# Attention with layer norm, then a gated feed-forward network with layer norm

A Trainium2 kernel in raw Bass, and a series of changes to it. Each change is traced through the code, then its result is given.

The kernel runs attention in 16 steps of 128 queries, grouped into 8 pairs that alternate between the two batches, and then a feed-forward network over 4 tiles of 512 columns; the first tile is woven into the last attention steps. Matmul operands are kept as a rounded float32r part and a remainder, multiplied in three products, and a branch drops the weight-remainder product when all feed-forward weight remainders are zero. The tensor engine fills the eight PSUM banks, the scalar engine computes Exp, Tanh and Gelu and rounds, the vector engine takes row maxima, remainders, gates and statistics, and Pool adds attention residuals, takes further remainders and computes inverse deviations. Three arenas are reused between attention and feed-forward buffers. Order between engines comes only from hand-placed semaphores, some preset with `sem_inc` so that first uses pass.

## The inputs

The reference program's inputs, by name, type and shape:

~~~text
L0_attn_X: float32 [2, 1024, 128]
L0_attn_W_q: float32 [128, 128]
L0_attn_W_k: float32 [128, 128]
L0_attn_W_v: float32 [128, 128]
L0_attn_b_q: float32 [128]
L0_attn_b_k: float32 [128]
L0_attn_b_v: float32 [128]
L0_ffn_w1_w: float32 [512, 128]
L0_ffn_w1_s: float32 [512]
L0_ffn_w2_w: float32 [512, 128]
L0_ffn_w2_s: float32 [512]
L0_ffn_h1_w: float32 [512, 512]
L0_ffn_h1_s: float32 [512]
L0_ffn_h2_w: float32 [512, 512]
L0_ffn_h2_s: float32 [512]
L0_ffn_w3_w: float32 [128, 512]
L0_ffn_w3_s: float32 [128]
~~~

## The kernel

This version passes the check below.

~~~python
from contextlib import ExitStack
import concourse.bass as bass
from concourse import mybir
F32 = mybir.dt.float32
F32R = mybir.dt.float32r
ALU = mybir.AluOpType
ACT = mybir.ActivationFunctionType
AX = mybir.AxisListType
P = 128
B, S, D = 2, 1024, 128
HID = 512
TILE = 512
NT = B * S // TILE
STEPS = B * S // P
PAIRS = STEPS // 2
KB = S // P
HC = HID // P
SCALE = D ** -0.5
EPS = 1e-5
W1, W2, W3, H1, H2 = 0, 1, 2, 3, 3 + HC
WCH = H2 + HC
RAW_SLOTS = 4
BUFS = 2
BQ, BK, S1, S2, HS1, HS2, S3 = 0, 1, 2, 2 + HC, 2 + 2 * HC, 2 + 3 * HC, 2 + 4 * HC
VECS = S3 + 1
def build(nc, xT, x, wqkv, bv, vecs, wffn, eye, out):
    with ExitStack() as ctx:
        def sb(name, shape, dt):
            return ctx.enter_context(nc.sbuf_tensor(name, shape, dt))
        def ps(name, shape):
            return ctx.enter_context(nc.psum_tensor(name, shape, F32))
        def sem(name):
            return ctx.enter_context(nc.semaphore(name))
        arena_a = sb("arena_a", [P, 16384], F32R)
        arena_b = sb("arena_b", [P, 5888], F32R)
        arena_c = sb("arena_c", [P, 6144], F32)
        pt_r = arena_a[:, 0:4096].rearrange("p (a k q) -> p a k q", a=2, k=KB)
        pt_l = arena_a[:, 4096:8192].rearrange("p (a k q) -> p a k q", a=2, k=KB)
        k_r = arena_a[:, 8192:10240]
        k_l = arena_a[:, 10240:12288]
        v_r = arena_a[:, 12288:14336].rearrange("p (n d) -> p n d", d=D)
        v_l = arena_a[:, 14336:16384].rearrange("p (n d) -> p n d", d=D)
        h1_r = arena_a[:, 0:2048].rearrange("p (c n) -> p c n", c=HC)
        h1_l = arena_a[:, 2048:4096].rearrange("p (c n) -> p c n", c=HC)
        h2_r = arena_a[:, 4096:6144].rearrange("p (c n) -> p c n", c=HC)
        h2_l = arena_a[:, 6144:8192].rearrange("p (c n) -> p c n", c=HC)
        xt_r = arena_b[:, 0:2048]
        xt_l = arena_b[:, 2048:4096]
        q_r = arena_b[:, 4096:4608].rearrange("p (a q) -> p a q", a=2)
        q_l = arena_b[:, 4608:5120].rearrange("p (a q) -> p a q", a=2)
        w_r = arena_b[:, 5120:5504].rearrange("p (w d) -> p w d", w=3)
        w_l = arena_b[:, 5504:5888].rearrange("p (w d) -> p w d", w=3)
        xt32 = arena_c[:, 0:2048]
        q32 = arena_c[:, 2048:4096]
        probs = arena_c[:, 4096:6144].rearrange("p (a k) -> p a k", a=2)
        tanh_g = arena_c[:, 0:1024].rearrange("p (a n) -> p a n", a=BUFS)
        u32 = arena_c[:, 1024:2048].rearrange("p (a n) -> p a n", a=BUFS)
        h0_32 = arena_c[:, 2048:3072].rearrange("p (a n) -> p a n", a=BUFS)
        yT = arena_c[:, 3072:3584]
        z = arena_c[:, 3584:4096].rearrange("p (j d) -> p j d", d=D)
        h32 = arena_c[:, 4096:6144].rearrange("p (a n) -> p a n", a=2 * BUFS)
        h0_r = sb("h0_r", [P, HC, TILE], F32R)
        h0_l = sb("h0_l", [P, HC, TILE], F32R)
        xn = sb("xn", [P, STEPS, D], F32)
        oT = sb("oT", [P, 2, 256], F32)
        attn = sb("attn", [P, 2, 2, D], F32)
        raw = sb("raw", [P, RAW_SLOTS, 512], F32)
        wf_r = sb("wf_r", [P, WCH, 512], F32R)
        wf_l = sb("wf_l", [P, WCH, 512], F32R)
        w32 = sb("w32", [P, 3, D], F32)
        bvb = sb("bvb", [P, D], F32)
        vec = sb("vec", [P, VECS], F32)
        bqs = sb("bqs", [P, 1], F32)
        half_s1 = sb("half_s1", [P, HC], F32)
        half_s1s2 = sb("half_s1s2", [P, HC], F32)
        ident = sb("ident", [P, P], F32)
        negmax = sb("negmax", [P, STEPS], F32)
        rowsum = sb("rowsum", [P, STEPS], F32)
        rinv = sb("rinv", [P, STEPS], F32)
        bn6 = sb("bn6", [P, 4, 6], F32)
        mv1 = sb("mv1", [P, STEPS, 2], F32)
        rstd1 = sb("rstd1", [P, STEPS], F32)
        mv2 = sb("mv2", [P, 4, 2], F32)
        rstd2 = sb("rstd2", [P, 4], F32)
        low_abs = sb("low_abs", [P, 512], F32)
        low_sum = sb("low_sum", [P, WCH], F32)
        low_flag = sb("low_flag", [1, 1], mybir.dt.int32)
        ones = sb("ones", [P, 1], F32)
        mhalf = sb("mhalf", [P, 4], F32)
        eps = sb("eps", [P, 4], F32)
        psum = ps("psum", [P, 8 * TILE])
        bank = [psum[:, TILE * i:TILE * (i + 1)] for i in range(8)]
        score = [psum[:, 2 * TILE * i:2 * TILE * (i + 1)] for i in range(2)]
        pt_ps = [bank[4], bank[5]]
        pv_ps, misc_ps = bank[6], bank[7]
        gate_ps, up_ps = bank[0], bank[1]
        h2_ps, h1_ps = [bank[2], bank[3]], [bank[4], bank[5]]
        y_ps, yn_ps = bank[6], bank[7]
        x1T_ps = [bank[3] if p in (PAIRS - 3, PAIRS - 2) else misc_ps for p in range(PAIRS)]
        xT_in = [sem(f"xT_in{t}") for t in range(NT)]
        wqkv_in, small_in, x_in, eye_in, out_stored = (
            sem("wqkv_in"), sem("small_in"), sem("x_in"), sem("eye_in"), sem("out_stored"))
        raw_in = [sem(f"raw_in{n}") for n in range(RAW_SLOTS)]
        wqkv_r, wqkv_l, bqs_ok = sem("wqkv_r"), sem("wqkv_l"), sem("bqs_ok")
        xT_r, xT_l = sem("xT_r"), sem("xT_l")
        k_done, q_done, v_done = sem("k_done"), sem("q_done"), sem("v_done")
        kr_ok, kl_ok, q32_ok = sem("kr_ok"), sem("kl_ok"), sem("q32_ok")
        v32_ok, vr_ok, vl_ok = sem("v32_ok"), sem("vr_ok"), sem("vl_ok")
        qr_ok, ql_ok = sem("qr_ok"), sem("ql_ok")
        s_done, max_ok, exp_ok, rinv_ok = sem("s_done"), sem("max_ok"), sem("exp_ok"), sem("rinv_ok")
        pt_done, ptr_ok, ptl_ok = sem("pt_done"), sem("ptr_ok"), sem("ptl_ok")
        pv_done, oT_ok, back_done, attn_ok = sem("pv_done"), sem("oT_ok"), sem("back_done"), sem("attn_ok")
        resid_ok, bn1_ok, mv1_ok = sem("resid_ok"), sem("bn1_ok"), sem("mv1_ok")
        var1_ok, rstd1_ok, centre1_ok, x1_ok = sem("var1_ok"), sem("rstd1_ok"), sem("centre1_ok"), sem("x1_ok")
        x1T_done, x1Tr_ok, x1Tl_ok = sem("x1T_done"), sem("x1Tr_ok"), sem("x1Tl_ok")
        wfr_ok, wfl_ok, consts_ok = sem("wfr_ok"), sem("wfl_ok"), sem("consts_ok")
        low_sum_ok, low_all, low_flag_ok = sem("low_sum_ok"), sem("low_all"), sem("low_flag_ok")
        half_s_ok, gate_done, up_done = sem("half_s_ok"), sem("gate_done"), sem("up_done")
        tanh_ok, u_ok = sem("tanh_ok"), sem("u_ok")
        h0_ok, h0r_ok, h0l_dve, h0l_pool = sem("h0_ok"), sem("h0r_ok"), sem("h0l_dve"), sem("h0l_pool")
        h1_done, h1r_ok, h1f_ok, h1l_ok = sem("h1_done"), sem("h1r_ok"), sem("h1f_ok"), sem("h1l_ok")
        h2_done, h2r_ok, h2f_ok, h2l_ok = sem("h2_done"), sem("h2r_ok"), sem("h2f_ok"), sem("h2l_ok")
        y_done, yT_ok, yn_done = sem("y_done"), sem("yT_ok"), sem("yn_done")
        z_ok, bn2_ok, mv2_ok, var2_ok, rstd2_ok, out_ok = (
            sem("z_ok"), sem("bn2_ok"), sem("mv2_ok"), sem("var2_ok"), sem("rstd2_ok"), sem("out_ok"))
        block = ctx.enter_context(nc.Block())
        @block.sync
        def _(sp):
            sp.sem_inc(out_stored, 16)
            sp.dma_start(w32[:], wqkv).then_inc(wqkv_in, 16)
            for t in range(NT):
                sp.dma_start(xt32[:, TILE * t:TILE * (t + 1)], xT[:, TILE * t:TILE * (t + 1)]).then_inc(xT_in[t], 16)
                if t == 0:
                    sp.dma_start(vec[:], vecs).then_inc(small_in, 16)
                    sp.dma_start(bvb[:], bv.broadcast_to([P, D])).then_inc(small_in, 16)
            sp.dma_start(ident[:], eye).then_inc(eye_in, 16)
            sp.dma_start(xn[:], x).then_inc(x_in, 16)
            for n in range(WCH):
                if n >= RAW_SLOTS:
                    sp.wait_ge(wfl_ok, n - RAW_SLOTS + 1)
                sp.dma_start(raw[:, n % RAW_SLOTS, :], wffn[:, n, :]).then_inc(raw_in[n % RAW_SLOTS], 16)
            with sp.Fori(0, NT) as t:
                sp.wait_ge(out_ok, t + 1)
                sp.dma_start(out[:, bass.ts(t, 4), :], z).then_inc(out_stored, 16)
            sp.wait_ge(out_stored, 16 * NT + 16)
        @block.tensor
        def _(pe):
            pe.sem_inc(h2_done, 1)
            pe.sem_inc(y_done, 1)
            pe.sem_inc(yn_done, 1)
            def split_product(dst, lhs, rhs, first, last):
                (ar, al), (br, bl) = lhs, rhs
                nc.tensor.matmul(dst, ar, br, start=first, stop=False)
                nc.tensor.matmul(dst, ar, bl, start=False, stop=False)
                return nc.tensor.matmul(dst, al, br, start=False, stop=last)
            def wcol(w):
                return w_r[:, w, :], w_l[:, w, :]
            pe.wait_ge(wqkv_l, 1)
            for t in range(NT):
                cols = slice(TILE * t, TILE * (t + 1))
                pe.wait_ge(xT_l, t + 1)
                split_product(bank[t], wcol(1), (xt_r[:, cols], xt_l[:, cols]), True, True).then_inc(k_done, 1)
                split_product(bank[4 + t], wcol(0), (xt_r[:, cols], xt_l[:, cols]), True, True).then_inc(q_done, 1)
            def scores(s):
                p, b = s // 2, s // 2 % 2
                q = slice(P * (s % 2), P * (s % 2) + P)
                pe.wait_ge(ql_ok, p + 1)
                if s == 0:
                    pe.wait_ge(kl_ok, 2)
                if s == 1:
                    pe.wait_ge(kl_ok, 4)
                if s >= 2:
                    pe.wait_ge(exp_ok, s - 1)
                for h in range(S // TILE):
                    keys = slice(S * b + TILE * h, S * b + TILE * (h + 1))
                    last = split_product(score[s % 2][:, TILE * h:TILE * (h + 1)],
                                         (q_r[:, p % 2, q], q_l[:, p % 2, q]),
                                         (k_r[:, keys], k_l[:, keys]), True, True)
                last.then_inc(s_done, 1)
            def turn_probs(s):
                pe.wait_ge(exp_ok, s + 1)
                for h in range(2):
                    if s == 0:
                        pe.wait_ge(v32_ok, h + 1)
                    else:
                        pe.wait_ge(ptl_ok, 2 * s - 1 + h)
                    for k in range(4):
                        last = nc.tensor.transpose(pt_ps[h][:, P * k:P * (k + 1)],
                                                   probs[:, s % 2, P * (4 * h + k):P * (4 * h + k + 1)], ident[:])
                    last.then_inc(pt_done, 1)
            def weigh_values(p, h):
                b = p % 2
                pe.wait_ge(ptl_ok, 4 * p + 3 + h)
                if h == 0:
                    if p < 2:
                        pe.wait_ge(vl_ok, 2 * p + 2)
                    if p == 0:
                        pe.wait_ge(v32_ok, 3)
                    else:
                        pe.wait_ge(oT_ok, p)
                for k in range(4 * h, 4 * h + 4):
                    last = split_product(pv_ps[:, 0:256], (v_r[:, KB * b + k, :], v_l[:, KB * b + k, :]),
                                         (pt_r[:, p % 2, k, :], pt_l[:, p % 2, k, :]), k == 0, k == KB - 1)
                if h == 1:
                    last.then_inc(pv_done, 1)
            def turn_back(p):
                pe.wait_ge(oT_ok, p + 1)
                if p == 0:
                    pe.wait_ge(v32_ok, 4)
                if p >= 2:
                    pe.wait_ge(x1Tl_ok, p - 1 if p < PAIRS - 1 else p - 2)
                if p:
                    pe.wait_ge(attn_ok, p)
                for u in range(2):
                    last = nc.tensor.transpose(misc_ps[:, D * u:D * (u + 1)], oT[:, p % 2, P * u:P * (u + 1)], ident[:])
                last.then_inc(back_done, 1)
            def turn_x1(p):
                pe.wait_ge(x1_ok, p + 1)
                if x1T_ps[p] is misc_ps:
                    pe.wait_ge(attn_ok, min(p + 2, PAIRS))
                if p and p != PAIRS - 3:
                    pe.wait_ge(x1Tl_ok, p)
                for u in range(2):
                    last = nc.tensor.transpose(x1T_ps[p][:, P * u:P * (u + 1)], xn[:, 2 * p + u, :], ident[:])
                last.then_inc(x1T_done, 1)
            scores(0)
            scores(1)
            for t in range(NT):
                pe.wait_ge(q32_ok, t + 1)
                for n in range(4):
                    blk = slice(TILE * t + P * n, TILE * t + P * (n + 1))
                    last = split_product(bank[4 + t][:, D * n:D * (n + 1)], (xt_r[:, blk], xt_l[:, blk]), wcol(2), True, True)
                last.then_inc(v_done, 1)
            pe.wait_ge(eye_in, 16)
            def attention_step(s):
                if s < STEPS:
                    turn_probs(s)
                if s + 2 < STEPS:
                    scores(s + 2)
                if s >= 4 and s % 2 == 0:
                    turn_back((s - 4) // 2)
                if s >= 2:
                    weigh_values((s - 2) // 2, s % 2)
                if s >= 7 and s % 2 == 1:
                    turn_x1((s - 7) // 2)
            for s in range(STEPS - 3):
                attention_step(s)
            pe.wait_ge(exp_ok, STEPS - 2)
            pe.wait_ge(low_sum_ok, WCH)
            pe.wait_ge(consts_ok, 3)
            nc.tensor.matmul(bank[2][0:1, 0:WCH], ones[:], low_sum[:], start=True, stop=True).then_inc(low_all, 1)
            turn_probs(STEPS - 3)
            pe.wait_ge(low_flag_ok, 1)
            has_low = pe.value_load(low_flag[0:1, 0:1], min_val=0, max_val=2**31 - 1)
            def rest(low):
                def ffn_product(dst, lhs, rhs, first, last):
                    (ar, al), (br, bl) = lhs, rhs
                    nc.tensor.matmul(dst, ar, br, start=first, stop=False)
                    if low:
                        nc.tensor.matmul(dst, al, br, start=False, stop=False)
                    return nc.tensor.matmul(dst, ar, bl, start=False, stop=last)
                def gated(t, c):
                    feats = slice(P * c, P * (c + 1))
                    cols = bass.ts(t, TILE)
                    pe.wait_ge(u_ok, HC * t + c + BUFS)
                    ffn_product(gate_ps, (wf_r[:, W1, feats], wf_l[:, W1, feats]),
                                (xt_r[:, cols], xt_l[:, cols]), True, True).then_inc(gate_done, 1)
                    pe.wait_ge(h0_ok, HC * t + c + 1)
                    ffn_product(up_ps, (wf_r[:, W2, feats], wf_l[:, W2, feats]),
                                (xt_r[:, cols], xt_l[:, cols]), True, True).then_inc(up_done, 1)
                def hidden1(t, c):
                    pe.wait_ge(h1f_ok, HC * t + c + 1)
                    for k in range(HC):
                        if c == 0:
                            pe.wait_ge(h0l_dve if k % 2 else h0l_pool, 2 * t + k // 2 + 2)
                        last = ffn_product(h1_ps[c % 2], (wf_r[:, H1 + k, P * c:P * (c + 1)], wf_l[:, H1 + k, P * c:P * (c + 1)]),
                                           (h0_r[:, k, :], h0_l[:, k, :]), k == 0, k == HC - 1)
                    last.then_inc(h1_done, 1)
                def hidden2(t, c):
                    pe.wait_ge(h2f_ok, HC * t + c + 1)
                    for k in range(HC):
                        if c == 0:
                            pe.wait_ge(h1l_ok, HC * t + k + 1 + BUFS)
                        last = ffn_product(h2_ps[c % 2], (wf_r[:, H2 + k, P * c:P * (c + 1)], wf_l[:, H2 + k, P * c:P * (c + 1)]),
                                           (h1_r[:, k, :], h1_l[:, k, :]), k == 0, k == HC - 1)
                    last.then_inc(h2_done, 1)
                def project(t):
                    pe.wait_ge(yT_ok, t + 1)
                    for k in range(HC):
                        pe.wait_ge(h2l_ok, HC * t + k + 1 + BUFS)
                        last = ffn_product(y_ps, (wf_r[:, W3, P * k:P * (k + 1)], wf_l[:, W3, P * k:P * (k + 1)]),
                                           (h2_r[:, k, :], h2_l[:, k, :]), k == 0, k == HC - 1)
                    last.then_inc(y_done, 1)
                def turn_y(t):
                    pe.wait_ge(yT_ok, t + 2)
                    pe.wait_ge(z_ok, t + 1)
                    for j in range(4):
                        last = nc.tensor.transpose(yn_ps[:, D * j:D * (j + 1)], yT[:, P * j:P * (j + 1)], ident[:])
                    last.then_inc(yn_done, 1)
                pe.wait_ge(x1Tl_ok, 2)
                scores(STEPS - 1)
                turn_x1(PAIRS - 5)
                weigh_values(PAIRS - 3, 1)
                pe.wait_ge(exp_ok, STEPS - 1)
                gated(0, 0)
                turn_probs(STEPS - 2)
                turn_back(PAIRS - 3)
                gated(0, 1)
                weigh_values(PAIRS - 2, 0)
                turn_probs(STEPS - 1)
                gated(0, 2)
                weigh_values(PAIRS - 2, 1)
                turn_x1(PAIRS - 4)
                gated(0, 3)
                turn_back(PAIRS - 2)
                weigh_values(PAIRS - 1, 0)
                weigh_values(PAIRS - 1, 1)
                hidden1(0, 0)
                turn_x1(PAIRS - 3)
                turn_back(PAIRS - 1)
                hidden1(0, 1)
                turn_x1(PAIRS - 2)
                def tile(t, first=False, last=False):
                    if not last:
                        gated(t + 1, 0)
                    hidden1(t, 2)
                    if not last:
                        gated(t + 1, 1)
                    hidden1(t, 3)
                    if not last:
                        gated(t + 1, 2)
                    if first:
                        turn_x1(PAIRS - 1)
                    hidden2(t, 0)
                    if first:
                        pe.wait_ge(x1Tl_ok, PAIRS - 1)
                    hidden2(t, 1)
                    if not last:
                        gated(t + 1, 3)
                    hidden2(t, 2)
                    hidden2(t, 3)
                    if not last:
                        hidden1(t + 1, 0)
                    project(t)
                    if not last:
                        hidden1(t + 1, 1)
                    if first:
                        pe.wait_ge(x1Tl_ok, PAIRS)
                    turn_y(t)
                tile(0, first=True)
                with pe.Fori(1, NT - 1) as t:
                    tile(t)
                tile(NT - 1, last=True)
            with pe.If(has_low != 0):
                rest(True)
            with pe.Else():
                rest(False)
        @block.scalar
        def _(act):
            for s in (h1f_ok, h2f_ok):
                act.sem_inc(s, BUFS)
            act.sem_inc(yT_ok, 1)
            for t in range(NT):
                act.wait_ge(xT_in[t], 16)
                nc.scalar.copy(xt_r[:, TILE * t:TILE * (t + 1)], xt32[:, TILE * t:TILE * (t + 1)]).then_inc(xT_r, 1)
            act.wait_ge(small_in, 32)
            act.wait_ge(bqs_ok, 1)
            for t in range(NT):
                cols = slice(TILE * t, TILE * (t + 1))
                act.wait_ge(k_done, t + 1)
                nc.scalar.activation(k_r[:, cols], bank[t], ACT.Identity, bias=vec[:, BK:BK + 1]).then_inc(kr_ok, 1)
                act.wait_ge(q_done, t + 1)
                nc.scalar.activation(q32[:, cols], bank[4 + t], ACT.Identity, bias=bqs[:], scale=SCALE).then_inc(q32_ok, 1)
            def soften(s):
                act.wait_ge(max_ok, s + 1)
                if s >= 2:
                    act.wait_ge(pt_done, 2 * s - 2)
                nc.scalar.activation(probs[:, s % 2, :], score[s % 2], ACT.Exp, bias=negmax[:, s:s + 1],
                                     accum_out=rowsum[:, s:s + 1]).then_inc(exp_ok, 1)
            def round_v(t):
                act.wait_ge(v32_ok, t + 1)
                nc.scalar.copy(v_r[:, 4 * t:4 * t + 4, :], xt32[:, TILE * t:TILE * (t + 1)].rearrange("p (n d) -> p n d", d=D)).then_inc(vr_ok, 1)
            def round_probs(s, h):
                p = s // 2
                act.wait_ge(pt_done, 2 * s + h + 1)
                if p >= 2:
                    act.wait_ge(pv_done, p - 1)
                nc.scalar.copy(pt_r[:, p % 2, 4 * h:4 * h + 4, P * (s % 2):P * (s % 2) + P],
                               pt_ps[h].rearrange("p (k q) -> p k q", q=P)).then_inc(ptr_ok, 1)
            def sum_low(n):
                act.wait_ge(wfl_ok, n + 1)
                if n:
                    act.wait_ge(low_sum_ok, n)
                nc.scalar.activation(low_abs[:], wf_l[:, n, :].bitcast(F32), ACT.Abs, scale=2.0 ** 64,
                                     accum_out=low_sum[:, n:n + 1]).then_inc(low_sum_ok, 1)
            def take_oT(p):
                act.wait_ge(pv_done, p + 1)
                if p >= 2:
                    act.wait_ge(back_done, p - 1)
                nc.scalar.copy(oT[:, p % 2, :], pv_ps[:, 0:256]).then_inc(oT_ok, 1)
            def divide(p):
                act.wait_ge(back_done, p + 1)
                act.wait_ge(rinv_ok, p + 1)
                if p >= 2:
                    act.wait_ge(resid_ok, p - 1)
                for u in range(2):
                    last = nc.scalar.activation(attn[:, p % 2, u, :], misc_ps[:, D * u:D * (u + 1)], ACT.Identity,
                                                scale=rinv[:, 2 * p + u:2 * p + u + 1])
                last.then_inc(attn_ok, 1)
            def round_x1(p):
                act.wait_ge(x1T_done, p + 1)
                nc.scalar.copy(xt_r[:, 256 * p:256 * (p + 1)], x1T_ps[p][:, 0:256]).then_inc(x1Tr_ok, 1)
            def tanh_gate(t, c):
                act.wait_ge(gate_done, HC * t + c + 1)
                act.wait_ge(u_ok, HC * t + c + 1)
                nc.scalar.activation(tanh_g[:, c % 2, :], gate_ps, ACT.Tanh, scale=half_s1[:, c:c + 1]).then_inc(tanh_ok, 1)
            def round_h0(t, c):
                act.wait_ge(h0_ok, HC * t + c + 2)
                nc.scalar.copy(h0_r[:, c, :], h0_32[:, c % 2, :]).then_inc(h0r_ok, 1)
            soften(0)
            round_v(0)
            round_v(1)
            for s in range(STEPS + 2):
                if s >= 4 and s % 2 == 0:
                    take_oT((s - 4) // 2)
                if s >= 5 and s % 2 == 1:
                    divide((s - 5) // 2)
                if s >= 8 and s % 2 == 0:
                    round_x1((s - 8) // 2)
                if s == STEPS - 2:
                    act.wait_ge(half_s_ok, 2)
                    tanh_gate(0, 0)
                if s < STEPS:
                    round_probs(s, 0)
                    round_probs(s, 1)
                if s + 1 < STEPS:
                    soften(s + 1)
                if s == 0:
                    round_v(2)
                    round_v(3)
                if 2 <= s < 2 + WCH:
                    sum_low(s - 2)
                if STEPS - 2 <= s <= STEPS:
                    tanh_gate(0, s - (STEPS - 3))
                    round_h0(0, s - (STEPS - 2))
            round_h0(0, 3)
            take_oT(PAIRS - 1)
            round_x1(PAIRS - 3)
            def gelu(t, c, psum, done, value, scale, dst_r, r_ok, f_ok, l_ok, slot):
                act.wait_ge(done, value)
                nc.scalar.activation(dst_r[:, c, :], psum[c % 2], ACT.Gelu, scale=vec[:, scale + c:scale + c + 1]).then_inc(r_ok, 1)
                act.wait_ge(l_ok, HC * t + c + 1)
                nc.scalar.activation(h32[:, slot + c % 2, :], psum[c % 2], ACT.Gelu, scale=vec[:, scale + c:scale + c + 1]).then_inc(f_ok, 1)
            def gelu1(t, c):
                if c == 0:
                    act.wait_ge(h2_done, HC * t + 1)
                gelu(t, c, h1_ps, h1_done, HC * t + c + 1, HS1, h1_r, h1r_ok, h1f_ok, h1l_ok, 0)
            def gelu2(t, c):
                if c == 0:
                    act.wait_ge(y_done, t + 1)
                gelu(t, c, h2_ps, h2_done, HC * t + c + 2, HS2, h2_r, h2r_ok, h2f_ok, h2l_ok, 2)
            def take_y(t):
                act.wait_ge(y_done, t + 2)
                act.wait_ge(yn_done, t + 1)
                nc.scalar.activation(yT, y_ps, ACT.Identity, scale=vec[:, S3:S3 + 1]).then_inc(yT_ok, 1)
            nc.scalar.preload_act_table(ACT.Gelu)
            gelu1(0, 0)
            divide(PAIRS - 1)
            gelu1(0, 1)
            round_x1(PAIRS - 2)
            def tile(t, first=False, last=False):
                if not last:
                    tanh_gate(t + 1, 0)
                gelu1(t, 2)
                if not last:
                    tanh_gate(t + 1, 1)
                gelu1(t, 3)
                if not last:
                    tanh_gate(t + 1, 2)
                    round_h0(t + 1, 0)
                    round_h0(t + 1, 1)
                if first:
                    round_x1(PAIRS - 1)
                gelu2(t, 0)
                gelu2(t, 1)
                if not last:
                    round_h0(t + 1, 2)
                    tanh_gate(t + 1, 3)
                gelu2(t, 2)
                if not last:
                    round_h0(t + 1, 3)
                gelu2(t, 3)
                if not last:
                    gelu1(t + 1, 0)
                take_y(t)
                if not last:
                    gelu1(t + 1, 1)
            tile(0, first=True)
            with act.Fori(1, NT - 1) as t:
                tile(t)
            tile(NT - 1, last=True)
        @block.vector
        def _(dve):
            for s in (u_ok, h1l_ok, h2l_ok):
                dve.sem_inc(s, BUFS)
            for s in (h0_ok, h0l_dve, z_ok):
                dve.sem_inc(s, 1)
            dve.wait_ge(wqkv_in, 16)
            nc.vector.tensor_copy(w_r, w32[:]).then_inc(wqkv_r, 1)
            dve.wait_ge(wqkv_r, 1)
            nc.vector.tensor_tensor(w_l, w32[:], w_r.bitcast(F32), ALU.subtract).then_inc(wqkv_l, 1)
            def split_xT(t):
                cols = slice(TILE * t, TILE * (t + 1))
                dve.wait_ge(xT_r, t + 1)
                nc.vector.tensor_tensor(xt_l[:, cols], xt32[:, cols], xt_r[:, cols].bitcast(F32), ALU.subtract).then_inc(xT_l, 1)
            def split_k(t):
                cols = slice(TILE * t, TILE * (t + 1))
                dve.wait_ge(kr_ok, t + 1)
                nc.vector.scalar_tensor_tensor(out=k_l[:, cols], in0=bank[t], scalar=vec[:, BK:BK + 1],
                                               in1=k_r[:, cols].bitcast(F32), op0=ALU.add, op1=ALU.subtract).then_inc(kl_ok, 1)
            split_xT(0)
            dve.wait_ge(small_in, 32)
            nc.vector.tensor_scalar(bqs[:], vec[:, BQ:BQ + 1], SCALE, None, ALU.mult).then_inc(bqs_ok, 1)
            for t in range(1, NT):
                split_xT(t)
            for t in range(NT):
                split_k(t)
            nc.vector.tensor_scalar(half_s1[:], vec[:, S1:S1 + HC], 0.5, None, ALU.mult).then_inc(half_s_ok, 1)
            dve.wait_ge(half_s_ok, 1)
            nc.vector.tensor_tensor(half_s1s2[:], half_s1[:], vec[:, S2:S2 + HC], ALU.mult).then_inc(half_s_ok, 1)
            def row_max(s):
                dve.wait_ge(s_done, s + 1)
                nc.vector.tensor_reduce(negmax[:, s:s + 1], score[s % 2], AX.X, ALU.max, negate=True).then_inc(max_ok, 1)
            def bias_v(t):
                dve.wait_ge(v_done, t + 1)
                dst = xt32[:, TILE * t:TILE * (t + 1)].rearrange("p (n d) -> p n d", d=D)
                src = bank[4 + t].rearrange("p (n d) -> p n d", d=D)
                nc.vector.tensor_tensor(dst, src, bvb[:].unsqueeze(1).broadcast_to([P, 4, D]), ALU.add).then_inc(v32_ok, 1)
            def split_probs(s, h):
                p = s // 2
                dve.wait_ge(ptr_ok, 2 * s + h + 1)
                q = slice(P * (s % 2), P * (s % 2) + P)
                nc.vector.tensor_tensor(pt_l[:, p % 2, 4 * h:4 * h + 4, q], pt_ps[h].rearrange("p (k q) -> p k q", q=P),
                                        pt_r[:, p % 2, 4 * h:4 * h + 4, q].bitcast(F32), ALU.subtract).then_inc(ptl_ok, 1)
            def invert_sums(p):
                dve.wait_ge(exp_ok, 2 * p + 2)
                nc.vector.reciprocal(rinv[:, 2 * p:2 * p + 2], rowsum[:, 2 * p:2 * p + 2]).then_inc(rinv_ok, 1)
            def stats1(p):
                dve.wait_ge(resid_ok, p + 1)
                for u in range(2):
                    nc.vector.bn_stats(bn6[:, u, :], xn[:, 2 * p + u, :]).then_inc(bn1_ok, 1)
                for u in range(2):
                    dve.wait_ge(bn1_ok, 2 * p + u + 1)
                    last = nc.vector.bn_aggr(mv1[:, 2 * p + u, :], bn6[:, u, :])
                last.then_inc(mv1_ok, 1)
            def normalise1(p):
                dve.wait_ge(rstd1_ok, p + 1)
                for s in (2 * p, 2 * p + 1):
                    last = nc.vector.tensor_scalar(xn[:, s, :], xn[:, s, :], mv1[:, s, 0:1], rstd1[:, s:s + 1], ALU.subtract, ALU.mult)
                last.then_inc(x1_ok, 1)
            def split_x1(p):
                dve.wait_ge(x1Tr_ok, p + 1)
                nc.vector.tensor_tensor(xt_l[:, 256 * p:256 * (p + 1)], x1T_ps[p][:, 0:256],
                                        xt_r[:, 256 * p:256 * (p + 1)].bitcast(F32), ALU.subtract).then_inc(x1Tl_ok, 1)
            def round_weights(n):
                dve.wait_ge(raw_in[n % RAW_SLOTS], 16 * (n // RAW_SLOTS + 1))
                nc.vector.tensor_copy(wf_r[:, n, :], raw[:, n % RAW_SLOTS, :]).then_inc(wfr_ok, 1)
            def gate_u(t, c):
                dve.wait_ge(tanh_ok, HC * t + c + 1)
                nc.vector.scalar_tensor_tensor(out=u32[:, c % 2, :], in0=tanh_g[:, c % 2, :], scalar=1.0,
                                               in1=gate_ps, op0=ALU.add, op1=ALU.mult).then_inc(u_ok, 1)
            def gate_h0(t, c):
                dve.wait_ge(u_ok, HC * t + c + 1 + BUFS)
                dve.wait_ge(up_done, HC * t + c + 1)
                dve.wait_ge(h0l_dve if c % 2 else h0l_pool, 2 * t + c // 2 + 1)
                nc.vector.scalar_tensor_tensor(out=h0_32[:, c % 2, :], in0=up_ps, scalar=half_s1s2[:, c:c + 1],
                                               in1=u32[:, c % 2, :], op0=ALU.mult, op1=ALU.mult).then_inc(h0_ok, 1)
            def gate(t, c):
                gate_u(t, c)
                gate_h0(t, c)
            def split_h0(t, c):
                dve.wait_ge(h0r_ok, HC * t + c + 1)
                nc.vector.tensor_tensor(h0_l[:, c, :], h0_32[:, c % 2, :], h0_r[:, c, :].bitcast(F32), ALU.subtract).then_inc(h0l_dve, 1)
            row_max(0)
            bias_v(0)
            bias_v(1)
            row_max(1)
            bias_v(2)
            bias_v(3)
            for s in range(STEPS + 2):
                if s >= 8 and s % 2 == 0:
                    split_x1((s - 8) // 2)
                if s == STEPS - 2:
                    dve.wait_ge(half_s_ok, 2)
                    gate(0, 0)
                if s == STEPS - 3:
                    dve.wait_ge(low_all, 1)
                    nc.vector.tensor_reduce(low_flag[:].bitcast(F32), bank[2][0:1, 0:WCH], AX.X, ALU.add).then_inc(low_flag_ok, 1)
                if s < STEPS:
                    split_probs(s, 0)
                    split_probs(s, 1)
                if s + 2 < STEPS:
                    row_max(s + 2)
                if s % 2 == 1 and s < STEPS:
                    invert_sums(s // 2)
                if s >= 6 and s % 2 == 0 and s < STEPS:
                    stats1((s - 6) // 2)
                if s < WCH:
                    round_weights(s)
                if s == STEPS - 2:
                    gate(0, 1)
                if s == STEPS - 1:
                    gate(0, 2)
                    split_h0(0, 1)
                if s == STEPS:
                    gate(0, 3)
                    stats1(PAIRS - 3)
                if s == STEPS + 1:
                    split_h0(0, 3)
                    stats1(PAIRS - 2)
            split_x1(PAIRS - 3)
            normalise1(PAIRS - 2)
            def split_h(t, c, f_ok, slot, dst_r, dst_l, l_ok):
                dve.wait_ge(f_ok, HC * t + c + 1 + BUFS)
                nc.vector.tensor_tensor(dst_l[:, c, :], h32[:, slot + c % 2, :], dst_r[:, c, :].bitcast(F32), ALU.subtract).then_inc(l_ok, 1)
            def split_h1(t, c):
                split_h(t, c, h1f_ok, 0, h1_r, h1_l, h1l_ok)
            def split_h2(t, c):
                split_h(t, c, h2f_ok, 2, h2_r, h2_l, h2l_ok)
            def add_residual2(t):
                dve.wait_ge(yn_done, t + 2)
                dve.wait_ge(out_stored, 16 * t + 16)
                nc.vector.tensor_tensor(z, yn_ps.rearrange("p (j d) -> p j d", d=D),
                                        xn[:, bass.ts(t, 4), :], ALU.add).then_inc(z_ok, 1)
            def stats2(t):
                dve.wait_ge(z_ok, t + 2)
                for j in range(4):
                    last = nc.vector.bn_stats(bn6[:, j, :], z[:, j, :])
                dve.drain()
                for j in range(4):
                    last = nc.vector.bn_aggr(mv2[:, j, :], bn6[:, j, :])
                last.then_inc(mv2_ok, 1)
            def normalise2(t):
                dve.wait_ge(rstd2_ok, t + 1)
                for j in range(4):
                    last = nc.vector.tensor_scalar(z[:, j, :], z[:, j, :], mv2[:, j, 0:1], rstd2[:, j:j + 1], ALU.subtract, ALU.mult)
                last.then_inc(out_ok, 1)
            split_h1(0, 0)
            stats1(PAIRS - 1)
            def tile(t, first=False, last=False):
                if not first:
                    add_residual2(t - 1)
                split_h1(t, 1)
                if not last:
                    gate(t + 1, 0)
                if first:
                    normalise1(PAIRS - 1)
                    split_x1(PAIRS - 2)
                else:
                    stats2(t - 1)
                split_h1(t, 2)
                if not last:
                    gate(t + 1, 1)
                split_h1(t, 3)
                if not last:
                    gate_u(t + 1, 2)
                if not first:
                    normalise2(t - 1)
                if not last:
                    split_h0(t + 1, 1)
                    gate_h0(t + 1, 2)
                if first:
                    split_x1(PAIRS - 1)
                split_h2(t, 0)
                split_h2(t, 1)
                if not last:
                    gate(t + 1, 3)
                split_h2(t, 2)
                if not last:
                    split_h0(t + 1, 3)
                split_h2(t, 3)
                if not last:
                    split_h1(t + 1, 0)
            tile(0, first=True)
            with dve.Fori(1, NT - 1) as t:
                tile(t)
            tile(NT - 1, last=True)
            add_residual2(NT - 1)
            stats2(NT - 1)
            normalise2(NT - 1)
        @block.gpsimd
        def _(pool):
            pool.sem_inc(h0l_pool, 1)
            nc.gpsimd.memset(mhalf[:], -0.5).then_inc(consts_ok, 1)
            nc.gpsimd.memset(eps[:], EPS).then_inc(consts_ok, 1)
            nc.gpsimd.memset(ones[:], 1.0).then_inc(consts_ok, 1)
            def split_q(p):
                i, b = p // 2, p % 2
                src = q32[:, S * b + 256 * i:S * b + 256 * (i + 1)]
                if p < 4:
                    pool.wait_ge(q32_ok, 2 * b + i // 2 + 1)
                if p >= 2:
                    pool.wait_ge(s_done, 2 * p - 2)
                nc.gpsimd.tensor_copy(q_r[:, p % 2, :], src).then_inc(qr_ok, 1)
                pool.wait_ge(qr_ok, p + 1)
                nc.gpsimd.tensor_tensor(q_l[:, p % 2, :], src, q_r[:, p % 2, :].bitcast(F32), ALU.subtract).then_inc(ql_ok, 1)
            def split_v(t):
                pool.wait_ge(vr_ok, t + 1)
                src = xt32[:, TILE * t:TILE * (t + 1)].rearrange("p (n d) -> p n d", d=D)
                nc.gpsimd.tensor_tensor(v_l[:, 4 * t:4 * t + 4, :], src, v_r[:, 4 * t:4 * t + 4, :].bitcast(F32), ALU.subtract).then_inc(vl_ok, 1)
            def add_residual(p):
                pool.wait_ge(attn_ok, p + 1)
                if p == 0:
                    pool.wait_ge(x_in, 16)
                nc.gpsimd.tensor_tensor(xn[:, 2 * p:2 * p + 2, :], attn[:, p % 2, :, :], xn[:, 2 * p:2 * p + 2, :], ALU.add).then_inc(resid_ok, 1)
            def normalise1(p):
                two = slice(2 * p, 2 * p + 2)
                pool.wait_ge(mv1_ok, p + 1)
                nc.gpsimd.tensor_scalar(rstd1[:, two], mv1[:, two, 1], EPS, None, ALU.add).then_inc(var1_ok, 1)
                pool.wait_ge(var1_ok, p + 1)
                pool.wait_ge(consts_ok, 3)
                nc.gpsimd.tensor_tensor(rstd1[:, two], rstd1[:, two], mhalf[:, 0:2], ALU.pow).then_inc(rstd1_ok, 1)
                if p < PAIRS - 2:
                    nc.gpsimd.tensor_tensor(xn[:, two, :], xn[:, two, :], mv1[:, two, 0:1].broadcast_to([P, 2, D]), ALU.subtract).then_inc(centre1_ok, 1)
                    pool.wait_ge(rstd1_ok, p + 1)
                    pool.wait_ge(centre1_ok, p + 1)
                    nc.gpsimd.tensor_tensor(xn[:, two, :], xn[:, two, :], rstd1[:, two].unsqueeze(2).broadcast_to([P, 2, D]), ALU.mult).then_inc(x1_ok, 1)
            def split_weights(n):
                pool.wait_ge(wfr_ok, n + 1)
                nc.gpsimd.tensor_tensor(wf_l[:, n, :], raw[:, n % RAW_SLOTS, :], wf_r[:, n, :].bitcast(F32), ALU.subtract).then_inc(wfl_ok, 1)
            def split_h0(t, c):
                pool.wait_ge(h0r_ok, HC * t + c + 1)
                nc.gpsimd.tensor_tensor(h0_l[:, c, :], h0_32[:, c % 2, :], h0_r[:, c, :].bitcast(F32), ALU.subtract).then_inc(h0l_pool, 1)
            split_q(0)
            split_q(1)
            for t in range(NT):
                split_v(t)
            for s in range(STEPS + 2):
                if s % 2 == 0 and s // 2 + 2 < PAIRS:
                    split_q(s // 2 + 2)
                if s >= 5 and s % 2 == 1:
                    add_residual((s - 5) // 2)
                if s == STEPS:
                    split_h0(0, 2)
                if s >= 6 and s % 2 == 0:
                    normalise1((s - 6) // 2)
                if s < WCH:
                    split_weights(s)
                if s == STEPS - 2:
                    split_h0(0, 0)
            normalise1(PAIRS - 2)
            add_residual(PAIRS - 1)
            normalise1(PAIRS - 1)
            def invert_std2(t):
                pool.wait_ge(mv2_ok, t + 1)
                nc.gpsimd.tensor_tensor(rstd2[:], mv2[:, :, 1], eps[:], ALU.add).then_inc(var2_ok, 1)
                pool.wait_ge(var2_ok, t + 1)
                nc.gpsimd.tensor_tensor(rstd2[:], rstd2[:], mhalf[:], ALU.pow).then_inc(rstd2_ok, 1)
            def tile(t, first=False):
                if not first:
                    invert_std2(t - 1)
                split_h0(t + 1, 0)
                split_h0(t + 1, 2)
            tile(0, first=True)
            with pool.Fori(1, NT - 1) as t:
                tile(t)
            for t in (NT - 2, NT - 1):
                invert_std2(t)
def kernel(L0_attn_X, L0_attn_W_q, L0_attn_W_k, L0_attn_W_v, L0_attn_b_q, L0_attn_b_k, L0_attn_b_v,
           L0_ffn_w1_w, L0_ffn_w1_s, L0_ffn_w2_w, L0_ffn_w2_s, L0_ffn_h1_w, L0_ffn_h1_s,
           L0_ffn_h2_w, L0_ffn_h2_s, L0_ffn_w3_w, L0_ffn_w3_s):
    import numpy as np
    import concourse.bacc as bacc
    from concourse.bass_utils import run_bass_kernel_spmd
    def chunked(w):
        wt = np.asarray(w).T
        return wt.reshape(-1, P, wt.shape[1]).transpose(1, 0, 2)
    def column(v):
        return np.asarray(v).reshape(-1, P).T
    x = np.ascontiguousarray(L0_attn_X)
    arrays = {
        "x": np.ascontiguousarray(x.reshape(B, NT, 2, P, D).transpose(3, 1, 0, 2, 4)).reshape(P, STEPS, D),
        "xT": np.ascontiguousarray(x.reshape(B * S, D).T),
        "wqkv": np.ascontiguousarray(np.stack([L0_attn_W_q, L0_attn_W_k, L0_attn_W_v], axis=1)),
        "bv": np.ascontiguousarray(L0_attn_b_v).reshape(1, D),
        "vecs": np.ascontiguousarray(np.concatenate([column(v) for v in (
            L0_attn_b_q, L0_attn_b_k, L0_ffn_w1_s, L0_ffn_w2_s, L0_ffn_h1_s, L0_ffn_h2_s, L0_ffn_w3_s)], axis=1)),
        "wffn": np.ascontiguousarray(np.concatenate(
            [chunked(L0_ffn_w1_w), chunked(L0_ffn_w2_w), chunked(L0_ffn_w3_w).reshape(P, 1, HID),
             chunked(L0_ffn_h1_w), chunked(L0_ffn_h2_w)], axis=1)),
        "eye": np.eye(P, dtype=np.float32),
    }
    nc = bacc.Bacc("TRN2", target_bir_lowering=False, num_devices=1)
    args = [nc.dram_tensor(n, arrays[n].shape, mybir.dt.from_np(arrays[n].dtype), kind="ExternalInput").ap()
            for n in ("xT", "x", "wqkv", "bv", "vecs", "wffn", "eye")]
    args.append(nc.dram_tensor("out", (P, STEPS, D), F32, kind="ExternalOutput").ap())
    build(nc, *args)
    r = run_bass_kernel_spmd(nc, [arrays], core_ids=[0])
    by_step = r.results[0]["out"].reshape(P, NT, B, 2, D)
    return np.ascontiguousarray(by_step.transpose(2, 1, 3, 0, 4)).reshape(B, S, D)
~~~

## The check

Each version is built for the chip and then run in the instruction-level simulator with its race detector on. The run must end, and the outputs must be finite and agree with the reference within bounds. A version can fail by a data race (a PSUM bank conflict among them), a semaphore race, a deadlock, NaN or inf, wrong values, a read of memory that it has not written, or a refusal by the build. The simulator fills memory that was never written with NaN and refuses most reads of bytes that still belong to an earlier tile.

## Change 1, to the kernel above

~~~diff
--- before.py
+++ after.py
@@ -445,6 +445,7 @@
                     round_h0(0, s - (STEPS - 2))
             round_h0(0, 3)
             take_oT(PAIRS - 1)
+            nc.scalar.preload_act_table(ACT.Gelu)
             round_x1(PAIRS - 3)
             def gelu(t, c, psum, done, value, scale, dst_r, r_ok, f_ok, l_ok, slot):
                 act.wait_ge(done, value)
@@ -463,7 +464,6 @@
                 act.wait_ge(y_done, t + 2)
                 act.wait_ge(yn_done, t + 1)
                 nc.scalar.activation(yT, y_ps, ACT.Identity, scale=vec[:, S3:S3 + 1]).then_inc(yT_ok, 1)
-            nc.scalar.preload_act_table(ACT.Gelu)
             gelu1(0, 0)
             divide(PAIRS - 1)
             gelu1(0, 1)
@@ -646,7 +646,6 @@
                     last = nc.vector.tensor_scalar(z[:, j, :], z[:, j, :], mv2[:, j, 0:1], rstd2[:, j:j + 1], ALU.subtract, ALU.mult)
                 last.then_inc(out_ok, 1)
             split_h1(0, 0)
-            stats1(PAIRS - 1)
             def tile(t, first=False, last=False):
                 if not first:
                     add_residual2(t - 1)
@@ -654,11 +653,13 @@
                 if not last:
                     gate(t + 1, 0)
                 if first:
-                    normalise1(PAIRS - 1)
                     split_x1(PAIRS - 2)
+                    stats1(PAIRS - 1)
                 else:
                     stats2(t - 1)
                 split_h1(t, 2)
+                if first:
+                    normalise1(PAIRS - 1)
                 if not last:
                     gate(t + 1, 1)
                 split_h1(t, 3)
@@ -738,10 +739,11 @@
             for s in range(STEPS + 2):
                 if s % 2 == 0 and s // 2 + 2 < PAIRS:
                     split_q(s // 2 + 2)
-                if s >= 5 and s % 2 == 1:
+                if s >= 5 and s % 2 == 1 and s < STEPS:
                     add_residual((s - 5) // 2)
                 if s == STEPS:
                     split_h0(0, 2)
+                    add_residual(PAIRS - 2)
                 if s >= 6 and s % 2 == 0:
                     normalise1((s - 6) // 2)
                 if s < WCH:
~~~

The change moves the Gelu table preload ahead of `round_x1(PAIRS - 3)`, delays the last pair's `stats1` and `normalise1` inside the first vector tile, and issues `add_residual(PAIRS - 2)` before `normalise1(PAIRS - 3)`. Two things are to be checked: whether `stats1(PAIRS - 2)` writes `bn6` only after the `bn_aggr` reads of `stats1(PAIRS - 3)` are ordered before it, and whether `add_residual(PAIRS - 2)` gets `attn_ok` without needing `normalise1(PAIRS - 3)`.

At `s == STEPS` the two `bn_aggr` of `stats1(PAIRS - 3)` read `bn6[:, 0, :]` and `bn6[:, 1, :]`; one step later `stats1(PAIRS - 2)` writes both again. In between, `split_h0(0, 3)` waits for `h0r_ok` 4, which goes back to `gate(0, 3)`, issued before those reads. Then comes `resid_ok` 7, given by `add_residual(PAIRS - 2)`. Before the diff Pool issued that call after `normalise1(PAIRS - 3)`, whose `pool.wait_ge(mv1_ok, p + 1)` asks for 6, the end of the reads. Now it stands ahead of that wait, and Pool has seen only `mv1_ok` 5. The `bn1_ok` waits cover `bn_stats`, not `bn_aggr`. Place in the vector queue is issue order, so nothing orders the `bn_stats` write behind the `bn_aggr` read.

`attn_ok` 7 comes from `divide(PAIRS - 2)`, which needs `resid_ok` 5 and `back_done` 7. `turn_back(PAIRS - 2)` asks for `oT_ok` 7, `attn_ok` 6 and `x1Tl_ok` 5, and the last rests on `normalise1(4)`. That place holds; the write of `bn6` is the race.

Verdict: it fails with a data race.

Result: the version failed with a data race.

~~~text
RaceCondition: Single-core race (core 0)
WRITE(bn6) without proper synchronization with prior op READ(bn6) which is DVE instruction #122, but this WRITE is only synchronized with DVE instructions through #121.
Prior Instruction I-2663 : DVE BNStatsAggregate wait:S[bn1_ok]>=11 out=[dt.float32@mv1_set+20:[[32, 128], [1, 2]]] in=[dt.float32@bn6_set:[[24, 128], [1, 6]]] 
Current Instruction I-2669 : DVE BNStats wait:S[resid_ok]>=7 out=[dt.float32@bn6_set:[[24, 128], [1, 6]]] in=[dt.float32@xn_set+1536:[[2048, 128], [1, 128]]]  update:S[bn1_ok]++1
~~~

## Change 2, to the kernel above

~~~diff
--- before.py
+++ after.py
@@ -463,7 +463,6 @@
                 act.wait_ge(y_done, t + 2)
                 act.wait_ge(yn_done, t + 1)
                 nc.scalar.activation(yT, y_ps, ACT.Identity, scale=vec[:, S3:S3 + 1]).then_inc(yT_ok, 1)
-            nc.scalar.preload_act_table(ACT.Gelu)
             gelu1(0, 0)
             divide(PAIRS - 1)
             gelu1(0, 1)
@@ -547,6 +546,8 @@
                 nc.vector.reciprocal(rinv[:, 2 * p:2 * p + 2], rowsum[:, 2 * p:2 * p + 2]).then_inc(rinv_ok, 1)
             def stats1(p):
                 dve.wait_ge(resid_ok, p + 1)
+                if p:
+                    dve.wait_ge(mv1_ok, p)
                 for u in range(2):
                     nc.vector.bn_stats(bn6[:, u, :], xn[:, 2 * p + u, :]).then_inc(bn1_ok, 1)
                 for u in range(2):
@@ -646,7 +647,6 @@
                     last = nc.vector.tensor_scalar(z[:, j, :], z[:, j, :], mv2[:, j, 0:1], rstd2[:, j:j + 1], ALU.subtract, ALU.mult)
                 last.then_inc(out_ok, 1)
             split_h1(0, 0)
-            stats1(PAIRS - 1)
             def tile(t, first=False, last=False):
                 if not first:
                     add_residual2(t - 1)
@@ -654,11 +654,13 @@
                 if not last:
                     gate(t + 1, 0)
                 if first:
-                    normalise1(PAIRS - 1)
                     split_x1(PAIRS - 2)
+                    stats1(PAIRS - 1)
                 else:
                     stats2(t - 1)
                 split_h1(t, 2)
+                if first:
+                    normalise1(PAIRS - 1)
                 if not last:
                     gate(t + 1, 1)
                 split_h1(t, 3)
@@ -738,10 +740,11 @@
             for s in range(STEPS + 2):
                 if s % 2 == 0 and s // 2 + 2 < PAIRS:
                     split_q(s // 2 + 2)
-                if s >= 5 and s % 2 == 1:
+                if s >= 5 and s % 2 == 1 and s < STEPS:
                     add_residual((s - 5) // 2)
                 if s == STEPS:
                     split_h0(0, 2)
+                    add_residual(PAIRS - 2)
                 if s >= 6 and s % 2 == 0:
                     normalise1((s - 6) // 2)
                 if s < WCH:
~~~

The change drops the Gelu preload, adds an `mv1_ok` wait to `stats1`, moves the last pair's `stats1` and `normalise1` later, and issues `add_residual(PAIRS - 2)` before `normalise1(PAIRS - 3)`. Two things are to be checked: whether `add_residual(PAIRS - 2)` gets `attn_ok` without needing `normalise1(PAIRS - 3)`, and whether every reuse of `bn6` by `stats1` is ordered after the previous pair's `bn_aggr` reads.

`add_residual(PAIRS - 2)` waits for `attn_ok` 7, from `divide(PAIRS - 2)` at scalar step 17. That call needs `rinv_ok` 7, `resid_ok` 5 and `back_done` 7. `turn_back(PAIRS - 2)` gives the last after `oT_ok` 7, `attn_ok` 6 and `x1Tl_ok` 5, and `x1Tl_ok` 5 goes back through `turn_x1(4)` to `x1_ok` 5, which Pool gives in `normalise1(4)` at step 14. `split_h0(0, 2)`, directly in front, needs `h0r_ok` 3, whose chain asks Pool for nothing later than `h0l_pool` 2, also from step 14. `normalise1(PAIRS - 3)` gives `x1_ok` 6, which none of these asks for.

`stats1` is called for p = 0 to 7 in rising order, and each call raises `mv1_ok` once, on its second `bn_aggr`. The vector queue is strict FIFO, so `dve.wait_ge(mv1_ok, p)` passes with both earlier reads over, whatever Pool's order.

The delayed `stats1(PAIRS - 1)` asks for `mv1_ok` 7 and `resid_ok` 8; `normalise1(PAIRS - 1)` still gives `x1_ok` 8 before `gate(1, 1)`, which the tensor engine needs ahead of `turn_x1(PAIRS - 1)`. The dropped preload carried no semaphore.

Verdict: it passes the check.

Result: the version passed the check.

## Change 3, on top of change 2

~~~diff
--- before.py
+++ after.py
@@ -445,6 +445,7 @@
                     round_h0(0, s - (STEPS - 2))
             round_h0(0, 3)
             take_oT(PAIRS - 1)
+            nc.scalar.preload_act_table(ACT.Gelu)
             round_x1(PAIRS - 3)
             def gelu(t, c, psum, done, value, scale, dst_r, r_ok, f_ok, l_ok, slot):
                 act.wait_ge(done, value)
@@ -659,8 +660,6 @@
                 else:
                     stats2(t - 1)
                 split_h1(t, 2)
-                if first:
-                    normalise1(PAIRS - 1)
                 if not last:
                     gate(t + 1, 1)
                 split_h1(t, 3)
~~~

The change adds a Gelu table preload before `round_x1(PAIRS - 3)` and removes the `normalise1(PAIRS - 1)` call from the first tile on the vector engine. Two things are to be checked: whether the activations after the preload each run with a table that holds their function, and whether `x1_ok` reaches the count `turn_x1(PAIRS - 1)` waits for, with that pair of `xn` normalised.

After the preload the scalar engine runs the copy of `round_x1(PAIRS - 3)`, then `gelu1(0, 0)`. The Trainium skill's page "ScalarE: Activation LUTs" says that copy and identity are in every table set and that the back end puts a load before an activation that needs one. The later `tanh_gate` calls are served that way, so this place holds.

Pool's `normalise1` raises `x1_ok` under `if p < PAIRS - 2:`, which is six times, for pairs 0 to 5. The vector call `normalise1(PAIRS - 2)` makes 7. The diff removes the only call that normalises pair 7 of `xn` and makes 8; Pool's own call for that pair stops at `rstd1`.

In the first tile the tensor engine reaches `turn_x1(PAIRS - 1)` and waits for `x1_ok` 8. The scalar engine stands in `round_x1(PAIRS - 1)` at `x1T_done` 8, behind it. The vector engine stands in `split_x1(PAIRS - 1)` at `x1Tr_ok` 8. Pool's `split_h0(1, 2)` wants `h0r_ok` 7, from `round_h0(1, 2)` behind `round_x1(PAIRS - 1)`. The sync engine waits for `out_ok` 1. No engine can move.

Verdict: it deadlocks.

Result: the version deadlocked.

~~~text
DeadlockException: Deadlock detected!
simulate(): machine quiescent with 11 timeline(s) still parked — deadlock:
  The program has branches, so an instruction said to be still to come may never run.
  Core 0: PE is stuck at I-1573 (EventSemaphore, just before kernel.py:224): x1_ok (Sem146) is 7 and must be >= 8. Everything found on this core that adds to it has run; DVE I-2685 (TensorScalarPtr, kernel.py:561) is the last in program order.
  Core 0: ACT is stuck at I-2253 (TensorCopy, kernel.py:412): x1T_done (Sem147) is 7 and must be >= 8. PE I-1575 (Matmult, kernel.py:224) would add 1, but comes 2 instructions after I-1573, where PE is stuck.
[cut]
~~~

## Change 4, to the kernel above

~~~diff
--- before.py
+++ after.py
@@ -251,6 +251,9 @@
             nc.tensor.matmul(bank[2][0:1, 0:WCH], ones[:], low_sum[:], start=True, stop=True).then_inc(low_all, 1)
             turn_probs(STEPS - 3)
             pe.wait_ge(low_flag_ok, 1)
+            scores(STEPS - 1)
+            weigh_values(PAIRS - 3, 1)
+            turn_x1(PAIRS - 5)
             has_low = pe.value_load(low_flag[0:1, 0:1], min_val=0, max_val=2**31 - 1)
             def rest(low):
                 def ffn_product(dst, lhs, rhs, first, last):
@@ -298,25 +301,21 @@
                         last = nc.tensor.transpose(yn_ps[:, D * j:D * (j + 1)], yT[:, P * j:P * (j + 1)], ident[:])
                     last.then_inc(yn_done, 1)
                 pe.wait_ge(x1Tl_ok, 2)
-                scores(STEPS - 1)
-                turn_x1(PAIRS - 5)
-                weigh_values(PAIRS - 3, 1)
-                pe.wait_ge(exp_ok, STEPS - 1)
-                gated(0, 0)
                 turn_probs(STEPS - 2)
                 turn_back(PAIRS - 3)
-                gated(0, 1)
+                gated(0, 0)
                 weigh_values(PAIRS - 2, 0)
                 turn_probs(STEPS - 1)
-                gated(0, 2)
+                gated(0, 1)
                 weigh_values(PAIRS - 2, 1)
                 turn_x1(PAIRS - 4)
-                gated(0, 3)
+                gated(0, 2)
                 turn_back(PAIRS - 2)
                 weigh_values(PAIRS - 1, 0)
+                gated(0, 3)
                 weigh_values(PAIRS - 1, 1)
+                turn_x1(PAIRS - 3)
                 hidden1(0, 0)
-                turn_x1(PAIRS - 3)
                 turn_back(PAIRS - 1)
                 hidden1(0, 1)
                 turn_x1(PAIRS - 2)
@@ -427,9 +426,6 @@
                     divide((s - 5) // 2)
                 if s >= 8 and s % 2 == 0:
                     round_x1((s - 8) // 2)
-                if s == STEPS - 2:
-                    act.wait_ge(half_s_ok, 2)
-                    tanh_gate(0, 0)
                 if s < STEPS:
                     round_probs(s, 0)
                     round_probs(s, 1)
@@ -440,9 +436,17 @@
                     round_v(3)
                 if 2 <= s < 2 + WCH:
                     sum_low(s - 2)
-                if STEPS - 2 <= s <= STEPS:
-                    tanh_gate(0, s - (STEPS - 3))
-                    round_h0(0, s - (STEPS - 2))
+                if s == STEPS - 2:
+                    act.wait_ge(half_s_ok, 2)
+                    tanh_gate(0, 0)
+                if s == STEPS - 1:
+                    tanh_gate(0, 1)
+                    round_h0(0, 0)
+                if s == STEPS:
+                    tanh_gate(0, 2)
+                    round_h0(0, 1)
+                    tanh_gate(0, 3)
+                    round_h0(0, 2)
             round_h0(0, 3)
             take_oT(PAIRS - 1)
             round_x1(PAIRS - 3)
@@ -608,13 +612,15 @@
                 if s < WCH:
                     round_weights(s)
                 if s == STEPS - 2:
+                    dve.wait_ge(half_s_ok, 2)
+                    gate(0, 0)
+                if s == STEPS - 1:
                     gate(0, 1)
-                if s == STEPS - 1:
+                if s == STEPS:
                     gate(0, 2)
                     split_h0(0, 1)
-                if s == STEPS:
+                    stats1(PAIRS - 3)
                     gate(0, 3)
-                    stats1(PAIRS - 3)
                 if s == STEPS + 1:
                     split_h0(0, 3)
                     stats1(PAIRS - 2)
@@ -740,14 +746,13 @@
                     split_q(s // 2 + 2)
                 if s >= 5 and s % 2 == 1:
                     add_residual((s - 5) // 2)
-                if s == STEPS:
-                    split_h0(0, 2)
                 if s >= 6 and s % 2 == 0:
                     normalise1((s - 6) // 2)
                 if s < WCH:
                     split_weights(s)
-                if s == STEPS - 2:
+                if s == STEPS - 1:
                     split_h0(0, 0)
+            split_h0(0, 2)
             normalise1(PAIRS - 2)
             add_residual(PAIRS - 1)
             normalise1(PAIRS - 1)
~~~

The change moves `scores(STEPS - 1)`, `weigh_values(PAIRS - 3, 1)` and `turn_x1(PAIRS - 5)` ahead of the branch, reorders the first tile's gating across the engines, and adds a `gate(0, 0)` call after `round_weights`. Two things are to be checked: whether `u_ok` and `h0_ok` get exactly the increments their waiters count, and whether `gated(0, 0)` writes `gate_ps` only after `soften(STEPS - 2)` has read that bank.

`u_ok` is preset to 2 and `h0_ok` to 1, and `gated(0, c)` waits for `u_ok` c + 2, so each gate may count once. At `STEPS - 2` the vector engine keeps its `gate(0, 0)` ahead of `split_probs` and now has another after `round_weights`. The first raises `u_ok` to 3, all that `gated(0, 1)` asks before its gate matmuls. On the way there, `turn_probs(STEPS - 1)` needs `ptl_ok` 30, from `split_probs(14, 1)`, which also stands before the second call. The tensor engine may therefore write `gate_ps`, bank 0, while the second `gate_u(0, 0)` reads it. That read waits only for `tanh_ok` 1, met long before. Nothing orders that TensorE write and that VectorE read of the bank, and the read can pair chunk 1's gate with chunk 0's tanh.

`u_ok` also runs one ahead, which opens `gated(0, 2)` before `gate_u(0, 1)` has read; that lies later in both queues.

For the other place, `turn_probs(STEPS - 2)` precedes `gated(0, 0)` and waits for `exp_ok` 15, which `soften(STEPS - 2)` gives. It holds, but bank 0 already collides.

Verdict: it fails with a data race.

Result: the version failed with a data race.

~~~text
PsumBankConflict: PSUM bank conflict (core 0): DVE READ(psum) and the earlier PE WRITE(psum) both use PSUM bank 0, partitions 0-31, and nothing orders them: the earlier instruction is PE instruction #479 and engine DVE is only synchronized with PE instructions through #457. Two engines may not access one 2048-byte PSUM bank within the same 32-partition quadrant at the same time, reads included and whether or not their bytes overlap (here partitions 0-127 on PE and 0-127 on DVE): the bank is one single-ported RAM per partition and the hardware does not arbitrate. On trn2 the NEFF runs to completion and NRT reports TRAINIUM_NC_ERROR_TYPE_PSUM_COLLISION (NRT_EXEC_COMPLETED_WITH_ERR, code 1004), a colliding read can return corrupted data and a colliding Activation or DVE write is mostly dropped; measured for every pairing of a PE write, an Activation read or write and a DVE read or write in one block, clean across quadrants and across banks. Order the two with a semaphore wait, or put them on different banks. (neuron-cc's scheduler fences such pairs, in a pass concourse does not run; Tile serializes the accesses to each PSUM bank.)
[cut]
~~~

## Change 5, to the kernel above

~~~diff
--- before.py
+++ after.py
@@ -251,6 +251,9 @@
             nc.tensor.matmul(bank[2][0:1, 0:WCH], ones[:], low_sum[:], start=True, stop=True).then_inc(low_all, 1)
             turn_probs(STEPS - 3)
             pe.wait_ge(low_flag_ok, 1)
+            scores(STEPS - 1)
+            weigh_values(PAIRS - 3, 1)
+            turn_x1(PAIRS - 5)
             has_low = pe.value_load(low_flag[0:1, 0:1], min_val=0, max_val=2**31 - 1)
             def rest(low):
                 def ffn_product(dst, lhs, rhs, first, last):
@@ -298,25 +301,21 @@
                         last = nc.tensor.transpose(yn_ps[:, D * j:D * (j + 1)], yT[:, P * j:P * (j + 1)], ident[:])
                     last.then_inc(yn_done, 1)
                 pe.wait_ge(x1Tl_ok, 2)
-                scores(STEPS - 1)
-                turn_x1(PAIRS - 5)
-                weigh_values(PAIRS - 3, 1)
-                pe.wait_ge(exp_ok, STEPS - 1)
-                gated(0, 0)
                 turn_probs(STEPS - 2)
                 turn_back(PAIRS - 3)
-                gated(0, 1)
+                gated(0, 0)
                 weigh_values(PAIRS - 2, 0)
                 turn_probs(STEPS - 1)
-                gated(0, 2)
+                gated(0, 1)
                 weigh_values(PAIRS - 2, 1)
                 turn_x1(PAIRS - 4)
-                gated(0, 3)
+                gated(0, 2)
                 turn_back(PAIRS - 2)
                 weigh_values(PAIRS - 1, 0)
+                gated(0, 3)
                 weigh_values(PAIRS - 1, 1)
+                turn_x1(PAIRS - 3)
                 hidden1(0, 0)
-                turn_x1(PAIRS - 3)
                 turn_back(PAIRS - 1)
                 hidden1(0, 1)
                 turn_x1(PAIRS - 2)
@@ -427,9 +426,6 @@
                     divide((s - 5) // 2)
                 if s >= 8 and s % 2 == 0:
                     round_x1((s - 8) // 2)
-                if s == STEPS - 2:
-                    act.wait_ge(half_s_ok, 2)
-                    tanh_gate(0, 0)
                 if s < STEPS:
                     round_probs(s, 0)
                     round_probs(s, 1)
@@ -440,9 +436,17 @@
                     round_v(3)
                 if 2 <= s < 2 + WCH:
                     sum_low(s - 2)
-                if STEPS - 2 <= s <= STEPS:
-                    tanh_gate(0, s - (STEPS - 3))
-                    round_h0(0, s - (STEPS - 2))
+                if s == STEPS - 2:
+                    act.wait_ge(half_s_ok, 2)
+                    tanh_gate(0, 0)
+                if s == STEPS - 1:
+                    tanh_gate(0, 1)
+                    round_h0(0, 0)
+                if s == STEPS:
+                    tanh_gate(0, 2)
+                    round_h0(0, 1)
+                    tanh_gate(0, 3)
+                    round_h0(0, 2)
             round_h0(0, 3)
             take_oT(PAIRS - 1)
             round_x1(PAIRS - 3)
@@ -590,9 +594,6 @@
             for s in range(STEPS + 2):
                 if s >= 8 and s % 2 == 0:
                     split_x1((s - 8) // 2)
-                if s == STEPS - 2:
-                    dve.wait_ge(half_s_ok, 2)
-                    gate(0, 0)
                 if s == STEPS - 3:
                     dve.wait_ge(low_all, 1)
                     nc.vector.tensor_reduce(low_flag[:].bitcast(F32), bank[2][0:1, 0:WCH], AX.X, ALU.add).then_inc(low_flag_ok, 1)
@@ -608,13 +609,15 @@
                 if s < WCH:
                     round_weights(s)
                 if s == STEPS - 2:
+                    dve.wait_ge(half_s_ok, 2)
+                    gate(0, 0)
+                if s == STEPS - 1:
                     gate(0, 1)
-                if s == STEPS - 1:
+                if s == STEPS:
                     gate(0, 2)
                     split_h0(0, 1)
-                if s == STEPS:
+                    stats1(PAIRS - 3)
                     gate(0, 3)
-                    stats1(PAIRS - 3)
                 if s == STEPS + 1:
                     split_h0(0, 3)
                     stats1(PAIRS - 2)
@@ -740,14 +743,13 @@
                     split_q(s // 2 + 2)
                 if s >= 5 and s % 2 == 1:
                     add_residual((s - 5) // 2)
-                if s == STEPS:
-                    split_h0(0, 2)
                 if s >= 6 and s % 2 == 0:
                     normalise1((s - 6) // 2)
                 if s < WCH:
                     split_weights(s)
-                if s == STEPS - 2:
+                if s == STEPS - 1:
                     split_h0(0, 0)
+            split_h0(0, 2)
             normalise1(PAIRS - 2)
             add_residual(PAIRS - 1)
             normalise1(PAIRS - 1)
~~~

The change moves `scores(STEPS - 1)`, `weigh_values(PAIRS - 3, 1)` and `turn_x1(PAIRS - 5)` ahead of the branch and shifts the first tile's gating later on every compute engine. Two things are to be checked: whether `gated(0, 0)` writes `gate_ps` only after `soften(STEPS - 2)` has read that bank, and whether the reordered waits on `tanh_ok`, `h0_ok`, `h0r_ok` and `h0l_pool` form no cycle.

`gate_ps` is `bank[0]`, part of `score[0]`, which `soften(STEPS - 2)` reads since 14 % 2 is 0. `turn_probs(STEPS - 2)` stands ahead of `gated(0, 0)` and starts with `pe.wait_ge(exp_ok, s + 1)`, here 15, the increment of that `soften`. `row_max(STEPS - 2)` read the bank earlier still, because `soften` waits for its `max_ok`. Both reads are over before the gate matmuls write.

`gate(0, 0)` is called once, and `gated(0, c)` needs `u_ok` c + 2 and `h0_ok` c + 1, so no gate after gate c - 1. `gate_h0(0, 2)` needs `h0l_pool` 2 from `split_h0(0, 0)`; that needs `h0r_ok` 1 and, in front of it, `attn_ok` 6, both given at scalar step 15. `gate_h0(0, 3)` needs `h0l_dve` 2 from `split_h0(0, 1)`, fed by `round_h0(0, 1)`, which precedes `tanh_gate(0, 3)`.

`split_h0(0, 2)` follows `add_residual(6)`, whose `attn_ok` 7 rests on `turn_back(PAIRS - 2)`, ahead of `gated(0, 3)`. It gives the `h0l_pool` 3 that `hidden1(0, 0)` asks for. Every chain leads to earlier work.

Verdict: it passes the check.

Result: the version passed the check.

## Change 6, to the kernel above

~~~diff
--- before.py
+++ after.py
@@ -608,13 +608,15 @@
                 if s < WCH:
                     round_weights(s)
                 if s == STEPS - 2:
+                    dve.wait_ge(half_s_ok, 2)
+                    gate(0, 0)
+                if s == STEPS - 1:
                     gate(0, 1)
-                if s == STEPS - 1:
+                if s == STEPS:
                     gate(0, 2)
                     split_h0(0, 1)
-                if s == STEPS:
+                    stats1(PAIRS - 3)
                     gate(0, 3)
-                    stats1(PAIRS - 3)
                 if s == STEPS + 1:
                     split_h0(0, 3)
                     stats1(PAIRS - 2)
~~~

The change, on the vector engine alone, adds a `gate(0, 0)` call after `round_weights` at `STEPS - 2`, runs `gate(0, 1)` and `gate(0, 2)` one step later, and puts `stats1(PAIRS - 3)` before `gate(0, 3)`. Two things are to be checked: whether the later gates leave no cycle with the unchanged tensor and scalar orders, and whether `u_ok` and `h0_ok` get exactly the increments their waiters count.

At step 15 the vector engine now runs `split_probs(15, h)` before `gate(0, 1)`. Those splits need `round_probs(15, h)`, behind `tanh_gate(0, 1)` and `round_h0(0, 0)`, and `turn_probs(15)`, behind `gated(0, 1)`; these ask of the gates only `u_ok` 3 and `h0_ok` 2, from `gate(0, 0)`. At step 16, `split_x1(4)` needs `turn_x1(4)`, behind `gated(0, 2)`, which needs no gate after gate 1. `stats1(PAIRS - 3)` needs `resid_ok` 6, from `add_residual(5)` behind `divide(5)`. No cycle arises.

`u_ok` starts at 2. The `gate(0, 0)` ahead of `split_probs` remains and makes it 3; the added one runs at the same step after `stats1(4)`. With 3, `gated(0, 1)` may start its gate matmuls into `gate_ps`, bank 0. The added `gate_u(0, 0)` waits only for `tanh_ok` 1, already reached, and reads bank 0 too. No wait separates that TensorE write from that VectorE read, so they collide in the bank.

The extra increments also bring `u_ok` to 4 and `h0_ok` to 3 early, opening `gated(0, 2)` before `gate(0, 1)` has run. That fault stands later in both queues.

Verdict: it fails with a data race.

Result: the version failed with a data race.

~~~text
PsumBankConflict: PSUM bank conflict (core 0): DVE READ(psum) and the earlier PE WRITE(psum) both use PSUM bank 0, partitions 0-31, and nothing orders them: the earlier instruction is PE instruction #459 and engine DVE is only synchronized with PE instructions through #455. Two engines may not access one 2048-byte PSUM bank within the same 32-partition quadrant at the same time, reads included and whether or not their bytes overlap (here partitions 0-127 on PE and 0-127 on DVE): the bank is one single-ported RAM per partition and the hardware does not arbitrate. On trn2 the NEFF runs to completion and NRT reports TRAINIUM_NC_ERROR_TYPE_PSUM_COLLISION (NRT_EXEC_COMPLETED_WITH_ERR, code 1004), a colliding read can return corrupted data and a colliding Activation or DVE write is mostly dropped; measured for every pairing of a PE write, an Activation read or write and a DVE read or write in one block, clean across quadrants and across banks. Order the two with a semaphore wait, or put them on different banks. (neuron-cc's scheduler fences such pairs, in a pass concourse does not run; Tile serializes the accesses to each PSUM bank.)
[cut]
~~~
